# A change to a kernel

A Trainium2 kernel in raw Bass. Each change is traced through the code before it is run; then its result is given, and at the end why.

## The inputs

From the reference program:

~~~python
kernel_name = 'mk_decoder_preln_d1_seqx_r8_20c5a9'
~~~

The reference program's inputs, by name, type and shape:

~~~text
x: float32 [8, 128, 128]
ctx_1024: float32 [8, 128, 128]
L0_attn_Wq: float32 [128, 128]
L0_attn_Wk: float32 [128, 128]
L0_attn_Wv: float32 [128, 128]
L0_attn_Wo: float32 [128, 128]
L0_attn_log_c: float32 []
L0_attn_log_beta: float32 []
L0_xattn_igate_kernel: float32 [384, 4]
L0_xattn_igate_bias: float32 [4]
L0_xattn_fgate_kernel: float32 [384, 4]
L0_xattn_fgate_bias: float32 [4]
L0_xattn_outnorm_scale: float32 [128]
L0_ffn_router_w: float32 [8, 128]
L0_ffn_gate_w: float32 [8, 128, 256]
L0_ffn_gate_b: float32 [8, 256]
L0_ffn_up_w: float32 [8, 128, 256]
L0_ffn_up_b: float32 [8, 256]
L0_ffn_down_w: float32 [8, 256, 128]
L0_ffn_down_b: float32 [8, 128]
~~~

## The kernel

This version passes the check below. Parts that the changes do not touch are left out, as marked.

~~~python
import numpy as np
import concourse.bass as bass
from concourse import mybir
from contextlib import ExitStack
B, S, D = 8, 128, 128
NT = B * S
H, DH = 16, 8
XH, XD = 4, 32
E, F, FC = 8, 256, 2
CB = 4
NCH = B // CB
CT = CB * S
# ... lines 13 to 19 stand in the diff
          (22, 1): [("back", 0, 9)], (23, 1): [("late", 0), ("late", 1)], (24, 0): [("late", 2)],
          (24, 1): [("late", 3), ("late", 4), ("late", 5)], (25, 0): [("late", 6)],
          (25, 1): [("late", 7), ("late", 8)], (26, 1): [("late", 9), ("late", 10)], (27, 0): [("late", 11)],
          (27, 1): [("late", 12), ("late", 13), ("back", 1, 5)], (28, 1): [("back", 1, 6)],
          (29, 1): [("back", 1, 7)], (30, 1): [("back", 1, 8)], (36, 2): [("back", 1, 9)]}
PE_AT = {(13, 5): [("front", 0, 1), ("of_context", 0)], (14, 6): [("of_rows", 0)],
         (22, 1): [("back", 0, 8), ("outs", 6), ("back", 0, 9), ("outs", 7)], (28, 1): [("back", 1, 5)],
# ... lines 27 to 32 stand in the diff
NU = 2 * B
M0 = NU + 6
WS = 3
LOWS = 2 * NCH
# ... lines 37 to 42 stand in the diff
C_BLK = 128
C_CM = 256
C_NSEL = 320
C_COL = C_NSEL
(K_ONE, K_C, K_G1, K_G2, K_M3, K_M36, K_EPS, K_SEPS, K_R8, K_HALF, K_1, K_HEPS, K_EPSB) = range(13)
# ... lines 48 to 67 left out
def constants():
    c = np.zeros((128, C_TOT), np.float32)
    p = np.arange(128)
    d = p // 4 % DH
# ... lines 72 to 114 left out
def decoder_layer(nc, x, ctx, ctx_t, wq_t, wk_t, wv_t, wo_t, log_c, log_beta, gates_k, gates_b,
# ... lines 116 to 121 left out
    with es:
        def sb(name, shape, dt=fp32):
            return es.enter_context(nc.sbuf_tensor(name, shape, dt))
        def over(old, shape, dt=fp32, at=0):
            n = int(np.prod(shape[1:]))
            axes = " ".join("abcd"[:len(shape) - 1])
            flat = old[0:shape[0], at:at + n]
            flat = flat if dt == fp32 else flat.bitcast(dt)
            return flat.rearrange(f"p ({axes}) -> p {axes}", **dict(zip("abcd", shape[1:])))
        def sem(name):
            return es.enter_context(nc.semaphore(name))
        q_dram = nc.dram_tensor("q_split", [NP, 4, SLOTS, DH, 4, PT_], bf16, kind="Internal").ap()
        k_dram = nc.dram_tensor("k_split", [NP, SLOTS, 2, 2, DH, 4, PT_], bf16, kind="Internal").ap()
        n_dram = nc.dram_tensor("n_split", [NP, 2, 2, DH, 4, PT_], bf16, kind="Internal").ap()
# ... lines 136 to 139 left out
        headblk = cf[:, C_BLK:C_BLK + 128]
        col = lambda k, p=slice(0, 128): cf[p, C_COL + k:C_COL + k + 1]
# ... lines 142 to 153 left out
        vmean = sb("vmean", [128, NCH, CB, XH])
# ... lines 155 to 161 left out
        wgu = over(wgu_mem, [128, E, 2, F])
        gub = sb("gub", [128, 2, E * FC])
        db = sb("db", [E, D])
        bst = sb("bst", [128, 2, CB, 6])
        mv = sb("mv", [128, 2, CB, 2])
        rs = sb("rs", [128, 2, 5, CB])
# ... lines 168 to 174 stand in the diff
        w1 = over(wgu_mem, [128, 2, CT])
        wd = over(proj_mem, [128, E * FC, D])
        u0, u1 = (wgu_mem[:, n * CT:(n + 1) * CT].bitcast(bf16).rearrange("p (s t) -> p s t", s=2) for n in (2, 3))
        split_mem = sb("split_mem", [128, NCH * SLOTS * CT])
        split = [split_mem[:, n * SLOTS * CT:(n + 1) * SLOTS * CT].bitcast(bf16)
                 .rearrange("p (s n t) -> p s n t", s=2, n=SLOTS) for n in range(NCH)]
        ctxT = over(split_mem, [128, NT], at=2048)
        ksl = sb("ksl", [128, CT], bf16)
        nsl = sb("nsl", [128, NCH, CT], bf16)
        vab = sb("vab", [128, B, 2, 4, 72])
        sk_, sn_ = ([sb(f"{n}{k}", [128, 4 * PB, 2, S], bf16) for k in range(2)] for n in ("stk", "stn"))
        sq_ = [sb(f"stq{k}", [128, 4, PT_], bf16) for k in range(2)]
        dist_mem = sb("dist_mem", [128, 10 * UW])
        e2 = over(dist_mem, [128, 2, UW])
        l1 = over(dist_mem, [128, 2, UW], at=2 * UW)
        sqn = sb("sqn", [128, UW])
        wt = over(dist_mem, [128, 2, UW], at=4 * UW)
        da = over(dist_mem, [128, 2, UW], at=6 * UW)
        prod = over(dist_mem, [128, 2, UW], at=8 * UW)
# ... lines 194 to 202 left out
        pT = over(proj_mem, [128, 2, UW], at=4 * CT)
        o_sb = sb("o_sb", [128, H, DH + 1])
        o_rec = sb("o_rec", [128, H])
        o_n = sb("o_n", [128, PB, H, DH])
# ... lines 207 to 209 left out
        gpre = sb("gpre", [128, NCH, CB, 2 * XH])
        gf = sb("gf", [128, NCH, 4, CB * XH])
        runmax = sb("runmax", [80, NCH, S])
        tops = runmax[:, :, :].rearrange("p c s -> p (c s)").bitcast(bf16).rearrange("p (c s two) -> p c s two", c=NCH, two=2)[:, :, :, 1]
        rblk = sb("rblk", [80, XH, S], bf16)
        aT = sb("aT", [128, NCH, CB * XH])
        enm = sb("enm", [128, NCH, CB * XH])
        dT = over(split_mem, [128, 2, XH, S], at=4096)
        cT = over(split_mem, [128, 2, XH, S], at=5120)
        hs = over(split_mem, [128, CB, XH, XD + 1], at=3072)
        hden = sb("hden", [128, 5, CB * XH])
        hn = over(split_mem, [128, CB * XH, XD], at=6144)
        hq = over(split_mem, [128, CB * XH, XD], at=7168)
        hst = over(split_mem, [128, 8, CB * XH], at=3072 + CB * XH * (XD + 1))
# ... lines 224 to 229 left out
        wtsT = sb("wtsT", [E, CT])
        x3T = over(dist_mem, [128, NT])
# ... lines 232 to 235 left out
        sil = over(dist_mem, [128, 2, CT], at=3 * NT)
        hT = over(dist_mem, [128, 4, CT], at=4 * NT)
        yw = over(dist_mem, [128, CB, D], at=NT)
        P1 = es.enter_context(nc.psum_tensor("P1", [128, 2, 512], fp32))
        P2 = es.enter_context(nc.psum_tensor("P2", [128, 2, 512], fp32))
        P3 = es.enter_context(nc.psum_tensor("P3", [128, 2, 512], fp32))
# ... lines 242 to 248 stand in the diff
                 "x1_done gt_done causal_done nmT_full t_full pv_done oT_full wo_full g_full pre_done l1p_done "
                 "lf_done cs_full aT_done ar_full rm_done rx_done rt_full em_done enm_done ex_full dT_done cT_done hs_done hr_done lg_full "
                 "lg_done re_done rexp_done wts_done wT_full wT_done bias_full acc_done xhl_done w_ready "
                 "whi_done gu_full sil_done h_done y_full y_done added qk_full par_ln o_rec_done nm0_done nm1_done "
                 "qk2_full hh_full hvar_done xhi_done wg_done xblk_zero passed blk_done "
                 "zeroed zeroed_n v_spread").split()
        sm = {n: sem(n) for n in names}
# ... lines 256 to 261 stand in the diff
            def __init__(self, i, k):
                self.i, self.k = i, k
            def __add__(self, d):
                return At(self.i, self.k + d)
            def __sub__(self, d):
                return At(self.i, self.k - d)
            def there(self):
                return self.i is not None or 0 <= self.k < NU
            def n(self, more=0):
                v = self.k + more
                if self.i is None:
# ... lines 273 to 275 left out
            def batch(self, more=0):
                v = 2 * (self.k // 4) + (self.k % 2) + more
                if self.i is None:
# ... lines 279 to 283 left out
        def wait(eng, name, n):
            if n is None or (isinstance(n, int) and n <= 0):
                return
            eng.wait_ge(sm[name], n)
        def pass_waits(eng):
            eng.sem_inc(sm["passed"], 1)
        def steps(step, first, last):
            for s in range(first, last + 1):
# ... lines 292 to 299 left out
        NO = {(k, c): 2 * k + c for k in range(3) for c in range(NCH)}
        HG = (((0, 4),), ((0, 4),))
        MV = ("mv0_done", "mv1_done", "mv2_done")
        def chunk(t, c):
            return t[:, c * CB:(c + 1) * CB]
        def tok(t, c, b=None):
# ... lines 306 to 330 stand in the diff
                sp.dma_start(sn_[k][last, :, j, :], norms).then_inc(stack_in[k], 16)
        def joint_bank(t):
            return PO[:, 384:512] if t.k == NU - 1 else PM[:, 0:128]
        def top_bank(t):
            return P2[0:24, 1, 0:64] if t.k in (NU - 3, NU - 2, NU - 1) and t.i is None else PM[0:24, 0:64]
        def front_banks(c):
            return (P1[:, 0, :], P1[:, 1, :]) if c == 0 else (P3[:, 0, :], P3[:, 1, :])
        def rows_bank(c):
            return PM[:, :] if c == 0 else P3[:, 0, :]
        def exp_bank(m):
            return P1[:, m % 2, :] if m < CB else P3[:, 0, :]
        def qk_bank(m):
            return P2[:, 0, :] if m < CB else PM[:, :]
        def cross_bank(m):
            return (P2[:, 1, :], PM[:, :])[m % 2] if m < CB else P3[:, 1, :]
        def back_banks(c):
            return (P1[:, 0, :], P1[:, 1, :]) if c == 0 else (P3[:, 0, :], P3[:, 1, :])
        def router_banks(c):
            return (PO[:, :], PO[:, :]) if c == 0 else (P3[:, 0, :], P3[:, 1, :])
        def y_bank(z, b):
            if z < 2 * E - 1:
                return PO[:, b * D:(b + 1) * D]
            return (PM[:, 0:D], P3[:, 0, 0:D], P3[:, 1, 0:D], PO[:, 0:D])[b]
        @block.sync
        def _(sp):
# ... lines 356 to 358 left out
            sp.dma_start(wq_sb[:, :], wq_t).then_inc(sm["wqkv_in"], 16)
            sp.dma_start(wk_sb[:, :], wk_t).then_inc(sm["wqkv_in"], 16)
            sp.dma_start(wv_sb[:, :], wv_t).then_inc(sm["wqkv_in"], 16)
# ... lines 362 to 375 left out
            for k in range(2):
                for j in range(2):
                    ones = slice(j * HALF + 6 * DH + 3, j * HALF + 6 * DH + 6)
                    sp.dma_start(sn_[k][ones, :, j, :], stack_init).then_inc(sm["stack0"], 16)
            sp.wait_ge(sm["stack0"], 64)
            def store_q(n, done):
                sp.wait_ge(sm["qsplit_done"], n // 2 + 1)
                sp.wait_ge(sm["low_done"], n // 2 * 2 + 2)
                cols = slice(n % 2 * PT_, (n % 2 + 1) * PT_)
                for jk in range(4):
                    rows = slice(jk * 32, (jk + 1) * 32)
                    sp.dma_start(q_dram[n, jk].rearrange("s d g t -> (d g) s t"),
                                 split[n // 2][rows, 0, :, cols]).then_inc(done, 16)
            def store_kn(n, k_done, n_done=None):
                sp.wait_ge(sm["split_done"], n // 2 + 1)
                cols = slice(n % 2 * PT_, (n % 2 + 1) * PT_)
                sp.dma_start(k_dram[n].rearrange("s j k d g t -> (j k d g) s t"),
                             split[n // 2][:, 1, :, cols]).then_inc(k_done, 16)
                if n_done is None:
                    return
                sp.dma_start(n_dram[n].rearrange("j k d g t -> (j k d g) t"), nsl[:, n // 2, cols]).then_inc(n_done, 16)
            def next_stack(bp, k):
# ... lines 398 to 408 stand in the diff
            next_stack(1, 0)
            store_q(2, stored[2])
            store_kn(2, stored[2], stored[2])
            next_stack(1, 1)
            store_q(3, stored[3])
            store_kn(3, stored[3], stored[3])
# ... lines 415 to 421 left out
            for bp in range(3, NP):
                for k in range(2):
                    next_stack(bp, k)
# ... lines 425 to 437 left out
        def _(pool):
            link = linker(pool, "chain_p")
            pool.memset(eps_col[:, :], LN_EPS).then_inc(sm["init_done"], 1)
            for k in range(2):
                pool.memset(sn_[k][:, :, :, :].rearrange("p g j t -> p (g j t)").bitcast(fp32), 0.0).then_inc(sm["zeroed_n"], 1)
            link(pool.memset(vab[:, :, :, :, :], 0.0))
            for k in range(2):
                v4 = [vab[:, :, k, n, :].rearrange("p b (h n) -> p b h n", n=DH + 1) for n in range(4)]
# ... lines 446 to 452 left out
            pool.memset(ctx1[:, :, :, XD], 1.0).then_inc(sm["init_done"], 1)
# ... lines 454 to 457 left out
            for c in range(NCH):
                for s in range(2):
                    pool.wait_ge(sm["split_c"], 2 * c + s + 1)
                    first_mid, low = ((3, 5), (2, 0))[s]
                    pool.tensor_tensor(split[c][:, s, low, :], r1[:, s, :], split[c][:, s, first_mid, :],
                                       ALU.subtract).then_inc(sm["low_done"], 1)
            pool.wait_ge(sm["cf_in"], 16)
            def step(s):
                g = s - 1
                if g.there():
                    wait(pool, "dist_done", g.n(1))
                    row = dist[:, g.k % 4, :]
                    cm = cf[:, C_CM:C_CM + ST]
                    cm2 = cm.unsqueeze(1).broadcast_to([128, 2, ST])
                    ends = row[:, 256:512].rearrange("p (j n) -> p j n", j=2)[:, :, 64:128].rearrange("p j (q n) -> p j q n", q=2)
                    pool.tensor_tensor(ends, ends, cm.unsqueeze(1).unsqueeze(1).broadcast_to([128, 2, 2, ST]), ALU.add)
                    for strip in (3, 1):
                        end = strip_of(row, strip)[:, :, strip * ST:(strip + 1) * ST]
# ... lines 476 to 484 left out
            def blocks(c):
                pool.wait_ge(sm["xblk_zero"], 16 * (c + 1))
                pool.wait_ge(sm["xT_done"], NO[1, c] + 1)
                for h in range(XH):
                    r = slice(h * XD, (h + 1) * XD)
                    link(pool.tensor_copy(xblk[c][r, :, h, :], tok(xT, c)[r, :].rearrange("p (b s) -> p b s", b=CB)))
                pool.sem_inc(sm["blk_done"], 1)
            def centre(c):
                pool.wait_ge(sm["ctx_in"], 32)
                pool.wait_ge(sm["vmean_done"], c + 1)
# ... lines 495 to 501 stand in the diff
                    pool.tensor_copy(v4[1][0:96, :, :, 0:DH], v4[0][0:96, :, :, 0:DH])
                    last = pool.tensor_copy(v4[3][0:HALF, :, 0:8:2, 0:DH], v4[0][0:HALF, :, 0:8:2, 0:DH])
                last.then_inc(sm["v_spread"], 1)
            for s in range(-1, NU + 1):
# ... lines 506 to 511 left out
            def prepare(z):
# ... lines 513 to 520 left out
                pool.tensor_tensor(lo, w, hi, ALU.subtract).then_inc(sm["w_ready"], 1)
# ... lines 522 to 536 left out
        def _(act):
            link = linker(act, "chain_a")
            A = act.activation
            act.preload_act_table_set("natural_log_exp_and_others")
            def parameters():
                act.wait_ge(sm["cf_in"], 16)
                act.wait_ge(sm["par_in"], 32)
                link(A(par_w[:, 0, :], par[:, :], ACT.Abs))
                link(A(par_w[:, 1, :], par_w[:, 0, :], ACT.Exp, scale=-1.0))
                A(par_w[:, 2, :], par_w[:, 1, :], ACT.Ln, bias=col(K_1)).then_inc(sm["par_ln"], 1)
            def rstd_start(n, var, eps, done, before, store):
                act.wait_ge(sm[before], n)
                link(A(store[0], var, ACT.Ln, bias=eps))
                A(store[1], store[0], ACT.Exp, scale=-0.5).then_inc(sm[done], 1)
            def norm_rstd(k, c):
                n = NO[k, c]
                wait(act, "xn_done", CB * (n - 1))
                rstd_start(CB * (c + 1), mv[:, n % 2, :, 1], eps_col[:, :], "r0_done", MV[k],
                           (rs[:, n % 2, 0, :], rs[:, n % 2, 1, :]))
# ... lines 556 to 575 stand in the diff
                act.wait_ge(sm["coef_done"], 1)
                wait(act, "split_done", c)
                for s in range(2):
                    act.wait_ge(sm["nrm_full"], 2 * c + s + 1)
# ... lines 580 to 598 stand in the diff
                wait(act, "t_full", t.n(1))
                wait(act, "pv_done", t.n(-1))
                if t.k == 0:
                    act.wait_ge(sm["low_done"], LOWS)
                    act.wait_ge(sm["split_done"], LOWS // 2)
                A(pT[:, t.k % 2, :], P3f, ACT.Exp, scale=nbeta[:, :]).then_inc(sm["pT_done"], 1)
            def outputs(x):
                act.wait_ge(sm["oT_full"], x.batch(1))
                wait(act, "wo_full", x.batch())
                A(oT[:, :], joint_bank(x), ACT.Copy).then_inc(sm["oT_done"], 1)
            def log_product(s):
                wait(act, "prod_done", s.n(1))
                wait(act, "ds_done", s.n())
                A(lp[:, :], prod[:, s.k % 2, :], ACT.Ln, scale=16.0).then_inc(sm["lp_done"], 1)
            def tops_taken(t):
                wait(act, "nmT_full", t.n(1))
                wait(act, "t_full", t.n())
                A(shift[0:24, :], top_bank(t).bitcast(bf16), ACT.Copy).then_inc(sm["shift_done"], 1)
            def distance(s):
                wait(act, "lp_done", s.n(1))
                wait(act, "t_full", s.n(-3))
                A(dist[:, s.k % 4, :], lp[:, :], ACT.Exp, scale=0.5).then_inc(sm["ds_done"], 1)
            def step(s):
# ... lines 622 to 624 left out
                if u.there():
# ... lines 626 to 628 left out
                    A(e2[:, p, :], P1f, ACT.Relu).then_inc(sm["e2_done"], 1)
                if u.there():
                    wait(act, "e2_done", u.n(1))
                    wait(act, "da_done", u.n(-1))
                    A(l1[:, p, :], e2[:, p, :], ACT.Ln, scale=LN_SHIFT, bias=LN_SHIFT * ATT_EPS).then_inc(sm["l1_done"], 1)
# ... lines 634 to 640 left out
                if u.there():
                    wait(act, "n1_full", u.n(1))
                    wait(act, "wt_done", u.n())
                    A(sqn[:, :], P2f, ACT.Square, scale=8 ** -0.5, bias=8 ** -0.5).then_inc(sm["sqn_done"], 1)
# ... lines 645 to 648 left out
                if u.there():
                    wait(act, "sqn_done", u.n(1))
                    wait(act, "prod_done", u.n(-1))
                    A(wt[:, p, :], sqn[:, :], ACT.Square, bias=0.5).then_inc(sm["wt_done"], 1)
# ... lines 653 to 660 left out
            def front(c, k):
# ... lines 662 to 665 left out
                if k == 2:
                    act.wait_ge(sm["tr_full"], n + 1)
                    A(tok(xT, c), rows_bank(c), ACT.Copy).then_inc(sm["xT_done"], 1)
                if k == 3:
# ... lines 670 to 672 left out
                    A(f[0], f[0], ACT.Ln, bias=1.0).then_inc(sm["l1p_done"], 1)
                if k == 4:
                    act.wait_ge(sm["em_done"], c + 1)
                    A(enm[:, c, :], gf[:, c, 3, :], ACT.Exp, scale=-1.0).then_inc(sm["enm_done"], 1)
            def rows(m):
# ... lines 678 to 684 left out
            def outs(m):
                act.wait_ge(sm["hh_full"], m + 1)
                if m == CB:
                    act.wait_ge(sm["hvar_done"], 1)
                    act.wait_ge(sm["hn_done"], 1)
                heads = cross_bank(m)[:, 0:132].rearrange("p (h n) -> p h n", h=XH)
                A(hs[:, m % CB, :, :], heads, ACT.Copy)
                A(hq[:, m % CB * XH:(m % CB + 1) * XH, :], heads[:, :, 0:XD], ACT.Square).then_inc(sm["hs_done"], 1)
            def back(c, k):
# ... lines 694 to 699 left out
                if k == 6:
                    evacuate_xT(n, back_banks(c)[0], tok(x3T, c))
                    act.wait_ge(sm["xT_done"], n + 1)
                    A(tok(xhi, c), tok(x3T, c), ACT.Copy).then_inc(sm["xhi_done"], 1)
                if k == 7:
                    act.wait_ge(sm["re_done"], c + 1)
                    e = rt[:, 2, :, :] if c == 0 else PM[:, 228:388].rearrange("p (k b e) -> p k b e", b=CB, e=E)[:, 2, :, :]
                    A(e, rt[:, 1, :, :], ACT.Exp).then_inc(sm["rexp_done"], 1)
                if k == 8:
                    act.wait_ge(sm["wT_full"], c + 1)
                    wait(act, "bias_full", c)
                    A(wtsT[:, :], router_banks(c)[0][0:E, :], ACT.Copy).then_inc(sm["wT_done"], 1)
            def silu(z):
                for f in range(FC):
# ... lines 714 to 716 left out
                    A(sil[:, f, :], (P1, P2)[f][:, 0, :], ACT.Silu, bias=gub[:, 0, one:one + 1]).then_inc(sm["sil_done"], 1)
# ... lines 718 to 772 left out
        def _(dve):
# ... lines 774 to 776 left out
            V.memset(sk_[1][:, :, :, :], 0.0).then_inc(sm["zeroed"], 1)
# ... lines 778 to 791 left out
            def root_seed(var, eps, t, half, r):
# ... lines 793 to 796 left out
                link(V.tensor_scalar(r.bitcast(i32), t.bitcast(i32), -1, 0x5F3759DF, ALU.mult, ALU.add))
            def root_step(t, half, r, to=None):
                link(V.tensor_tensor(t, half, r, ALU.mult))
                link(V.tensor_tensor(t, t, r, ALU.mult))
                link(V.scalar_tensor_tensor(r if to is None else to, t, 1.5, r, ALU.add, ALU.mult))
# ... lines 802 to 808 left out
            def norm_rows(n, src, c):
                p = n % 2
                if n != NO[2, 1]:
                    dve.wait_ge(sm["r0_done"], n + 1)
                    refine(mv[:, p, :, 1], LN_EPS, rs[:, p, 1, :], rs[:, p, 2, :], rs[:, p, 4, :])
                wait(dve, "tr_full", n)
                for b in range(CB):
                    V.tensor_scalar(xn[:, b, :], src[:, c * CB + b, :], mv[:, p, b, 0:1], rs[:, p, 4, b:b + 1],
                                    ALU.subtract, ALU.mult).then_inc(sm["xn_done"], 1)
            for c in range(NCH):
# ... lines 819 to 824 left out
            V.tensor_copy(wg[:, 2 * XH:], cf[:, C_MEAN:C_MEAN + XH])
            V.tensor_tensor(wg[:, 0:2 * XH], wg_raw[:, 1, :], wg_raw[:, 2, :], ALU.add).then_inc(sm["wg_done"], 1)
            for c in range(NCH):
                for s in range(2):
# ... lines 829 to 837 stand in the diff
                    dve.wait_ge(sm["wn_done"], 2 * c + s + 1)
                    link(V.scalar_tensor_tensor(w1[:, s, :], u0[:, s, :], col(K_G1), wn[:, s, :], ALU.mult, ALU.add))
                    link(V.tensor_copy(u1[:, s, :], w1[:, s, :]))
                    dst = split[c][:, 0, 6, :] if s == 0 else ksl[:, :]
                    last = V.scalar_tensor_tensor(dst, u1[:, s, :], col(K_G2), w1[:, s, :], ALU.mult, ALU.add)
                    if s == 0:
                        last.then_inc(sm["qsplit_done"], 1)
                    else:
                        link(last)
                V.tensor_scalar(split[c][:, 1, 7, :], ksl[:, :], col(K_M3), None, ALU.mult)
                V.tensor_scalar(nsl[:, c, :], ksl[:, :], col(K_M36), None, ALU.mult).then_inc(sm["split_done"], 1)
            def at(s, place):
                stages = dict(front=front, back=back, stat=stat, late=late)
                for stage, *which in DVE_AT.get((s, place), ()):
                    stages[stage](*which)
            def taken(t):
# ... lines 854 to 857 left out
                o = PO[:, bl * 144:(bl + 1) * 144].rearrange("p (h n) -> p h n", n=DH + 1)
                V.tensor_copy(o_sb[:, :, :], o).then_inc(sm["o_copied"], 1)
            def inverted(t):
                dve.wait_ge(sm["o_copied"], t.batch(1))
                V.reciprocal(o_rec[:, :], o_sb[:, :, DH]).then_inc(sm["o_rec_done"], 1)
            def divided(t):
                dve.wait_ge(sm["o_rec_done"], t.batch(1))
                V.tensor_tensor(o_n[:, t.k % 2, :, :], o_sb[:, :, 0:DH],
                                o_rec[:, :].unsqueeze(2).broadcast_to([128, H, DH]), ALU.mult).then_inc(sm["o_done"], 1)
# ... lines 867 to 871 left out
            def far_argument(s):
# ... lines 873 to 876 left out
                V.scalar_tensor_tensor(da[:, p, :], l1[:, p, :], 2.0, P2f, ALU.mult, ALU.add).then_inc(sm["da_done"], 1)
# ... lines 878 to 883 left out
            def product(s):
# ... lines 885 to 887 left out
                V.scalar_tensor_tensor(prod[:, p, :], e2[:, p, :], ATT_EPS, wt[:, p, :], ALU.add,
                                       ALU.mult).then_inc(sm["prod_done"], 1)
# ... lines 890 to 895 left out
            def lowest(low, part):
# ... lines 897 to 904 left out
                if part == 1:
                    wait(dve, "nm0_done", low.n(1))
                    V.tensor_tensor(nm[:, low.k % 2, 1, :], nm[:, low.k % 2, 0, :], nm_top[:, low.k % 2, 0:8],
                                    ALU.subtract).then_inc(sm["nm1_done"], 1)
                if part == 2:
                    wait(dve, "nm1_done", low.n(1))
                    V.tensor_tensor(nm[:, low.k % 2, 2, :], nm[:, low.k % 2, 1, :], nm_top[:, low.k % 2, 8:16],
                                    ALU.subtract).then_inc(sm["nm_done"], 1)
# ... lines 913 to 951 left out
            def stat(b):
# ... lines 953 to 955 left out
                V.bn_aggr(mv[:, p, b % CB, :], bst[:, p, b % CB, :]).then_inc(sm["mv1_done"], 1)
            def front(c, k):
# ... lines 958 to 975 left out
                if k == 4:
                    dve.wait_ge(sm["l1p_done"], c + 1)
                    V.tensor_tensor(gf[:, c, 2, :], gf[:, c, 1, :], gf[:, c, 0, :], ALU.subtract).then_inc(sm["lf_done"], 1)
                if k == 5:
                    dve.wait_ge(sm["cs_full"], c + 1)
                    V.tensor_copy(gf[:, c, 1, :], G[:, 48:64])
                    V.tensor_tensor(aT[:, c, :].rearrange("p (b h) -> p b h", b=CB), gpre[:, c, :, 0:XH],
                                    G[:, 48:64].rearrange("p (b h) -> p b h", b=CB), ALU.subtract).then_inc(sm["aT_done"], 1)
                if k == 6:
# ... lines 985 to 987 left out
                    V.tensor_tensor_scan(runmax[0:CB * XH, c, :], R, one, -3e38, ALU.max, ALU.mult).then_inc(sm["rm_done"], 1)
# ... lines 989 to 994 left out
                    V.tensor_tensor(rblk[:, :, :], tops[:, c, :].unsqueeze(1).broadcast_to(full),
                                    cb[0:80, B_HEAD:B_HEAD + XH].unsqueeze(2).broadcast_to(full), ALU.mult).then_inc(sm["rx_done"], 1)
# ... lines 997 to 999 left out
            def rows(m):
# ... lines 1001 to 1003 left out
                V.scalar_tensor_tensor(cT[:, m % 2].rearrange("p h s -> p (h s)"), qk_bank(m), XD ** -0.5,
                                       dT[:, m % 2].rearrange("p h s -> p (h s)"), ALU.mult,
                                       ALU.mult).then_inc(sm["cT_done"], 1)
# ... lines 1007 to 1017 left out
            def denominator(c, g):
                den, st, gain = scratch(c)
                b0, b1, some, _ = group(c, g)
# ... lines 1021 to 1027 left out
            def variance(c, g):
                den, st, gain = scratch(c)
                b0, b1, some, _ = group(c, g)
                link(V.tensor_reduce(st[:, 5, some], hq[:, some, :], AX.X, ALU.add))
                link(V.scalar_tensor_tensor(st[:, 5, some], st[:, 5, some], 1.0 / XD, hden[:, 2, some], ALU.mult, ALU.mult))
                V.tensor_tensor(st[:, 2, some], st[:, 5, some], hden[:, 2, some], ALU.mult).then_inc(sm["hvar_done"], 1)
            def gained(c, g):
                den, st, gain = scratch(c)
                b0, b1, some, _ = group(c, g)
                dve.wait_ge(sm["hs_done"], CB * c + b1)
                V.tensor_tensor(gain[:, some, :].rearrange("p (b h) n -> p b h n", h=XH), hs[:, b0:b1, :, 0:XD],
                                scale_row[:, :].rearrange("p (h n) -> p h n", h=XH).unsqueeze(1).broadcast_to([128, b1 - b0, XH, XD]),
                                ALU.mult).then_inc(sm["hn_done"], 1)
            def head_root(c, g):
                b0, b1, some, _ = group(c, g)
# ... lines 1043 to 1048 left out
            def normed(c, g):
                den, st, gain = scratch(c)
                b0, b1, some, count = group(c, g)
                dve.wait_ge(sm["hn_done"], count)
                link(V.tensor_tensor(gain[:, some, :], gain[:, some, :],
                                     hst[:, 7, some].unsqueeze(2).broadcast_to([128, (b1 - b0) * XH, XD]), ALU.mult))
            def joined(c, g):
                den, st, gain = scratch(c)
                b0, b1, some, _ = group(c, g)
                t = slice(c * CB + b0, c * CB + b1)
                link(V.tensor_tensor(x2[:, t, :], x1[:, t, :], gain[:, some, :].rearrange("p (b h) n -> p b (h n)", h=XH), ALU.add))
            def second_stats(c, g):
                b0, b1, _, _ = group(c, g)
# ... lines 1062 to 1083 left out
            def late(k):
# ... lines 1085 to 1103 left out
                if k == 10:
                    dve.wait_ge(sm["mv2_done"], 2 * CB)
# ... lines 1106 to 1108 left out
            def back(c, k):
# ... lines 1110 to 1113 left out
                if k == 6:
                    dve.wait_ge(sm["xhi_done"], c + 1)
                    V.tensor_tensor(tok(xlo, c), tok(x3T, c), tok(xhi, c), ALU.subtract).then_inc(sm["xhl_done"], 1)
# ... lines 1117 to 1128 left out
                if k == 8:
# ... lines 1130 to 1141 left out
                    V.tensor_tensor(chunk(wts, c), route[4][:, :, :], rsum[:, 3, :].unsqueeze(2).broadcast_to(all_), ALU.mult).then_inc(sm["wts_done"], 1)
# ... lines 1143 to 1148 left out
            def hidden(z):
                for f in range(FC):
# ... lines 1151 to 1153 left out
                    V.scalar_tensor_tensor(hT[:, z % 2 * 2 + f, :], (P1, P2)[f][:, 1, :], gub[:, 1, one:one + 1],
                                           sil[:, f, :], ALU.add, ALU.mult).then_inc(sm["h_done"], 1)
# ... lines 1156 to 1175 left out
            def tail():
# ... lines 1177 to 1222 left out
                front(1, 6)
                head(0, 0, 0)
                front(1, 7)
                head(0, 0, 1)
                head(0, 0, 2)
                rows(4)
# ... lines 1229 to 1232 left out
                rows(5)
                back(0, 5)
                rows(6)
                back(0, 6)
                rows(7)
                back(0, 7)
                back(0, 8)
# ... lines 1240 to 1249 left out
        def _(pe):
            def mm(out_, lhsT, rhs, start=True, stop=True, **more):
                return nc.tensor.matmul(out_, lhsT, rhs, start=start, stop=stop, **more)
            def transpose_rows(n, P):
                for b in range(CB):
# ... lines 1255 to 1281 stand in the diff
            def scores(u, P, right, done):
                k, bl = u.k % 4 // 2, u.k % 2
                for strip in (3, 2, 1, 0):
                    for g in range(4):
                        q = sq_[k][:, g, bl * S + strip * ST:bl * S + (strip + 1) * ST]
# ... lines 1287 to 1295 stand in the diff
                    stages[stage](*which)
            def projected(t):
                pe.wait_ge(sm["oT_done"], t.batch(1))
                mm(joint_bank(t), oT[:, :], wo_sb[:, :]).then_inc(sm["wo_full"], 1)
            def values(t):
# ... lines 1301 to 1306 left out
                out_ = PO[:, bl * 144:(bl + 1) * 144]
                for g in range(4):
                    for n in (0, 2, 4, 1, 3):
                        w = pT[:, t.k % 2, n * S + g * ST:n * S + (g + 1) * ST]
                        first = 2 * (4 * k + g)
                        if n == 4:
                            last = mm(out_[ST:2 * ST, first * 9:first * 9 + 18], w, vab[:, b, k, 3, g * 18:(g + 1) * 18])
                            continue
                        for strip, j, _ in BLOCKS[n]:
                            of = {3: 0, 2: 1, 0: 2}[strip]
                            at_ = (first + j) * 9
                            last = mm(out_[strip * ST:(strip + 1) * ST, at_:at_ + 9], w,
                                      vab[:, b, k, of, (2 * g + j) * 9:(2 * g + j + 1) * 9])
                last.then_inc(sm["pv_done"], 1)
            def maxima(t):
                wait(pe, "nm_done", t.n(1))
                wait(pe, "shift_done", t.n())
                if t.k == NU - 4:
                    pe.wait_ge(sm["xT_done"], NO[1, 0] + 1)
# ... lines 1326 to 1328 left out
                    x_ = t - 3
                    if x_.ends_batch():
                        wait(pe, "x1_done", x_.batch(1))
                mm(top_bank(t).bitcast(bf16), nm_top[:, t.k % 2, :], ident_b,
                   is_transpose=True).then_inc(sm["nmT_full"], 1)
# ... lines 1334 to 1339 stand in the diff
                    strip, j, _ = block[0]
                    c1, c2 = B_SEL + 2 * strip + j, B_SEL2 + (n - 2) * S
                    pick = cb[:, c1:c1 + 1].to_broadcast([128, S]) if len(block) == 1 else cb[:, c2:c2 + S]
                    last = mm(to, pick, shift[:, :], start=False)
                last.then_inc(sm["t_full"], 1)
            def joined(t):
# ... lines 1346 to 1351 left out
                mm(joint_bank(t), o_n[:, t.k % 2, :, :].rearrange("p h n -> p (h n)"), ident, is_transpose=True).then_inc(sm["oT_full"], 1)
            def step(s):
                k_ = s.k
                u = s + 1
                if u.there():
# ... lines 1357 to 1370 stand in the diff
                if t.ends_batch():
                    projected(t)
                t = s - 3
                if t.there():
# ... lines 1375 to 1384 left out
            pe.wait_ge(sm["init_done"], 2)
# ... lines 1386 to 1388 left out
            def of_context(c):
# ... lines 1390 to 1392 left out
                for b in range(CB):
                    last = mm(G[:, b * 3 * XH:(b + 1) * 3 * XH], tok(ctxT, c, b), wg[:, :])
                last.then_inc(sm["gc_full"], 1)
            def of_rows(c):
                G = front_banks(c)[1]
                pe.wait_ge(sm["xT_done"], NO[1, c] + 1)
                if c == 1:
                    pe.wait_ge(sm["vmean_done"], c + 1)
                for b in range(CB):
                    last = mm(G[:, 96 + b * 2 * XH:96 + (b + 1) * 2 * XH], tok(xT, c, b), wg_raw[:, 0, :])
# ... lines 1403 to 1406 left out
            def front(c, k):
# ... lines 1408 to 1410 left out
                if k == 3:
                    pe.wait_ge(sm["lf_done"], c + 1)
                    mm(G[:, 48:64], tri[:, :], gf[:, c, 2, :]).then_inc(sm["cs_full"], 1)
                if k == 4:
                    pe.wait_ge(sm["aT_done"], c + 1)
                    mm(Z[0:CB * XH, 0:S], aT[:, c, :], ident, is_transpose=True).then_inc(sm["ar_full"], 1)
                if k == 5:
                    pe.wait_ge(sm["rm_done"], c + 1)
                    mm(G[:, 64:80], runmax[0:CB * XH, c, :], ident[0:CB * XH, 0:CB * XH], is_transpose=True).then_inc(sm["rt_full"], 1)
# ... lines 1420 to 1434 left out
            def qk(m):
# ... lines 1436 to 1443 left out
                mm(qk_bank(m), tok(ctxT, c, b), xblk[c][:, b].rearrange("p h s -> p (h s)")).then_inc(sm["qk2_full"], 1)
            def outs(m):
# ... lines 1446 to 1454 left out
            def back(c, k):
# ... lines 1456 to 1460 left out
                if k == 6:
                    pe.wait_ge(sm["xT_done"], NO[2, c] + 1)
# ... lines 1463 to 1478 left out
            def gate_up(z):
                c = z // E
                pe.wait_ge(sm["w_ready"], z + 1)
                if z == 0:
                    pe.wait_ge(sm["exp_in"], 48)
                    pe.wait_ge(sm["lg_done"], 1)
                    pe.wait_ge(sm["xT_done"], NO[2, 0] + 1)
# ... lines 1486 to 1608 left out
~~~

## The check

Each version is built for the chip and then run in the instruction-level simulator with its race detector on. The run must end, and the outputs must be finite and agree with the reference within bounds. A version can fail by a data race, a semaphore race, a deadlock, NaN or inf, wrong values, a read of memory that it has not written, or a refusal by the build. The simulator fills memory that was never written with NaN and refuses most reads of bytes that still belong to an earlier tile.

## Change 1, to the kernel above

~~~diff
--- before.py
+++ after.py
@@ -13,7 +13,7 @@
 PB = 2
 NP = B // PB
 PT_ = PB * S
-ACT_AT = {(13, 1): [("front", 0, 0)], (14, 2): [("front", 0, 2)], (22, 1): [("back", 0, 8), ("outs", 6)], (22, 2): [("outs", 7)],
+ACT_AT = {(0, 1): [("copy_values", 1, 0)], (1, 1): [("copy_values", 1, 1)], (13, 1): [("front", 0, 0)], (14, 2): [("front", 0, 2)], (22, 1): [("back", 0, 8), ("outs", 6)], (22, 2): [("outs", 7)],
           (28, 1): [("back", 1, 6)], (29, 2): [("back", 1, 7)], (32, 1): [("back", 1, 8)]}
 DVE_AT = {(9, 5): [("stat", 0)], (10, 4): [("stat", 1)], (12, 4): [("stat", 2)], (13, 3): [("stat", 3)],
           (13, 7): [("front", 0, 1)],
@@ -27,6 +27,7 @@
          (29, 1): [("back", 1, 6)], (32, 1): [("back", 1, 8)], (36, 2): [("back", 1, 9)]}
 POOL_BLOCKS = 1
 WAIT_BIAS = 13
+WARM_UP = (8, 1)
 WARM = (3, 5)
 LAST_STEP = 14
 HALF = S // 2
@@ -37,6 +38,7 @@
 UW = 640
 ST = S // 4
 SLOTS = 8
+EARLY_Q, EARLY_K = 6, 7
 LN_EPS, ATT_EPS, HEAD_EPS = 1e-5, 1e-8, 1e-6
 FAR = 1e30
 C_ID = 0
@@ -168,7 +170,6 @@
         xn = sb("xn", [128, CB, D])
         xT = sb("xT", [128, NT])
         proj_mem = sb("proj_mem", [128, 8 * CT])
-        qkf = over(proj_mem, [128, 2, CT])
         qk_sq = over(proj_mem, [128, 2, CT], at=2 * CT)
         wn = over(proj_mem, [128, 2, CT], at=4 * CT)
         r1 = over(proj_mem, [128, 2, CT], at=6 * CT)
@@ -242,7 +243,7 @@
         PO = es.enter_context(nc.psum_tensor("PO", [128, 512], fp32))
         PM = es.enter_context(nc.psum_tensor("PM", [128, 512], fp32))
         names = ("cf_in par_in cb_in wqkv_in misc_in ctx_in exp_in stack0 out_done qsplit_done "
-                 "q0_stored k0_stored hn_done mv0_done mv1_done mv2_done r0_done xn_done tr_full xT_done v_full nrm_full qkf_done "
+                 "q0_stored k0_stored hn_done mv0_done mv1_done mv2_done r0_done xn_done tr_full xT_done v_full nrm_full first_done "
                  "sq_done v_done wn_done split_b split_c split_done low_done centred vmean_done gc_full coef_done init_done chain_a "
                  "chain_d chain_p d2_full n1_full e2_done l1_done sqn_done wt_done lp_done ds_done pT_done "
                  "shift_done oT_done ge_done da_done sel_done prod_done dist_done nm_done o_copied o_done "
@@ -256,6 +257,7 @@
         x_in = [sem(f"x_in{c}") for c in range(NCH)]
         stored = [sem(f"stored{p}") for p in range(NP)]
         stack_in = [sem(f"stack_in{k}") for k in range(2)]
+        parts_in = [sem(f"parts_in{k}") for k in range(2)]
         P1f, P2f, P3f = (P[:, :, :].rearrange("p a n -> p (a n)")[:, 0:UW] for P in (P1, P2, P3))
         block = es.enter_context(nc.Block())
         class At:
@@ -306,25 +308,15 @@
             return t[:, c * CT:(c + 1) * CT] if b is None else t[:, c * CT + b * S:c * CT + (b + 1) * S]
         def wide(t, *shape):
             return t.broadcast_to(list(shape))
-        def load_stack(sp, bp, k, first=False):
+        def load_stack(sp, bp, k):
             n = bass.ds(bp, 1)
             half = [slice(j * HALF, (j + 1) * HALF) for j in range(2)]
-            if first:
-                for j in range(2):
-                    rows = slice((2 * j + k) * 32, (2 * j + k + 1) * 32)
-                    last = slice(j * HALF + HALF - DH, (j + 1) * HALF)
-                    sp.dma_start(sn_[k][last, :, j, :], nsl[rows, 0, 0:PT_].rearrange("p (b t) -> p b t", t=S)).then_inc(stack_in[k], 16)
-                sp.wait_ge(sm["q0_stored"], 64)
             for j in range(2):
                 q = q_dram[n, 2 * j + k].rearrange("a s d g t -> (a s d) (g t)")
                 sp.dma_start(sq_[k][half[j], :, :].rearrange("p g t -> p (g t)"), q).then_inc(stack_in[k], 16)
-            if first:
-                sp.wait_ge(sm["k0_stored"], 16)
             for j in range(2):
                 keys = k_dram[n, :, j, k].rearrange("a s d g (b t) -> (a s) d (g b) t", t=S)
                 sp.dma_start(sk_[k][half[j], :, j, :], keys).then_inc(stack_in[k], 16)
-            if first:
-                return
             for j in range(2):
                 last = slice(j * HALF + HALF - DH, (j + 1) * HALF)
                 norms = n_dram[n, j, k].rearrange("a d g (b t) -> (a d) (g b) t", t=S)
@@ -398,11 +390,49 @@
                 sp.wait_ge(sm["d2_full"], bp * 4 + (2 * k - 2))
                 sp.wait_ge(sm["n1_full"], bp * 4 + (2 * k - 2))
                 load_stack(sp, bp, k)
-            store_q(0, sm["q0_stored"])
-            store_kn(0, sm["k0_stored"])
+            def q_slot(k, slot):
+                for j in range(2):
+                    rows, to = slice((2 * j + k) * 32, (2 * j + k + 1) * 32), j * HALF + slot * DH
+                    sp.dma_start(sq_[k][to:to + DH, :, :], split[0][rows, 0, slot, 0:PT_]).then_inc(parts_in[k], 16)
+            def last_keys(k):
+                for j in range(2):
+                    rows = slice((2 * j + k) * 32, (2 * j + k + 1) * 32)
+                    last = slice(j * HALF + HALF - DH, (j + 1) * HALF)
+                    for t, row in ((sk_, split[0][rows, 1, SLOTS - 1, 0:PT_]), (sn_, nsl[rows, 0, 0:PT_])):
+                        sp.dma_start(t[k][last, :, j, :], row.rearrange("p (b t) -> p b t", t=S)).then_inc(parts_in[k], 16)
+            def early_queries(k):
+                for j in range(2):
+                    q = q_dram[0, 2 * j + k, 0:EARLY_Q].rearrange("s d g t -> (s d) (g t)")
+                    to = slice(j * HALF, j * HALF + EARLY_Q * DH)
+                    sp.dma_start(sq_[k][to, :, :].rearrange("p g t -> p (g t)"), q).then_inc(stack_in[k], 16)
+            def early_keys(k):
+                for j in range(2):
+                    keys = k_dram[0, 0:EARLY_K, j, k].rearrange("s d g (b t) -> s d (g b) t", t=S)
+                    to = slice(j * HALF, j * HALF + EARLY_K * DH)
+                    sp.dma_start(sk_[k][to, :, j, :], keys).then_inc(stack_in[k], 16)
+            sp.wait_ge(sm["low_done"], 1)
+            for jk in range(4):
+                rows = slice(jk * 32, (jk + 1) * 32)
+                sp.dma_start(q_dram[0, jk, 0:EARLY_Q].rearrange("s d g t -> (d g) s t"),
+                             split[0][rows, 0, 0:EARLY_Q, 0:PT_]).then_inc(sm["q0_stored"], 16)
+            for k in range(2):
+                q_slot(k, SLOTS - 1)
+            sp.wait_ge(sm["low_done"], 2)
+            sp.dma_start(k_dram[0, 0:EARLY_K].rearrange("s j k d g t -> (j k d g) s t"),
+                         split[0][:, 1, 0:EARLY_K, 0:PT_]).then_inc(sm["k0_stored"], 16)
+            sp.wait_ge(sm["q0_stored"], 64)
+            for k in range(2):
+                early_queries(k)
+            sp.wait_ge(sm["qsplit_done"], 1)
+            for k in range(2):
+                q_slot(k, EARLY_Q)
             sp.wait_ge(sm["zeroed"], 1)
-            for k in range(2):
-                load_stack(sp, 0, k, first=True)
+            sp.wait_ge(sm["k0_stored"], 16)
+            early_keys(0)
+            sp.wait_ge(sm["split_done"], 1)
+            last_keys(0)
+            early_keys(1)
+            last_keys(1)
             store_q(1, stored[1])
             store_kn(1, stored[1], stored[1])
             sp.wait_ge(stored[1], 96)
@@ -495,7 +525,7 @@
                 pool.tensor_tensor(chunk(ctx1, c)[:, :, :, 0:XD], chunk(ctx_sb, c).rearrange("p b (h d) -> p b h d", h=XH),
                                    vmean[:, c, :, :].unsqueeze(3).broadcast_to([128, CB, XH, XD]), ALU.add).then_inc(sm["centred"], 1)
             def spread(c):
-                pool.wait_ge(sm["v_done"], c + 1)
+                pool.wait_ge(sm["v_done"], 2 * c + 2)
                 rows = slice(c * CB, (c + 1) * CB)
                 for k in range(2):
                     v4 = [vab[:, rows, k, n, :].rearrange("p b (h n) -> p b h n", n=DH + 1) for n in range(4)]
@@ -556,20 +586,28 @@
             def evacuate_xT(n, src, dst):
                 act.wait_ge(sm["tr_full"], n + 1)
                 A(dst, src, ACT.Copy).then_inc(sm["xT_done"], 1)
+            def copy_values(c, k):
+                act.wait_ge(sm["v_full"], c + 1)
+                v4 = [vab[:, c * CB:(c + 1) * CB, k, n, :].rearrange("p b (h n) -> p b h n", n=DH + 1) for n in range(4)]
+                A(v4[0][:, :, :, 0:DH], P3[:, 0, :].rearrange("p (b k h n) -> p b k h n", b=CB, k=2, h=8)[:, :, k, :, :],
+                  ACT.Copy)
+                A(v4[2][96:128, :, :, 0:DH],
+                  PO[96:128, :].rearrange("p (b k h n) -> p b k h n", b=CB, k=2, h=8)[:, :, k, :, :], ACT.Copy)
+                A(v4[3][HALF:128, :, 1:8:2, 0:DH],
+                  P3[HALF:128, 1, 0:256].rearrange("p (b k h n) -> p b k h n", b=CB, k=2, h=4)[:, :, k, :, :],
+                  ACT.Copy).then_inc(sm["v_done"], 1)
             act.wait_ge(sm["init_done"], 1)
             norm_rstd(0, 0)
             parameters()
             evacuate_xT(NO[0, 0], PM[:, :], tok(xT, 0))
             norm_rstd(0, 1)
             for c in range(NCH):
-                wait(act, "split_b", 2 * c)
                 wait(act, "nrm_full", 2 * c)
                 for s in range(2):
                     act.wait_ge(sm["qk_full"], 2 * c + s + 1)
                     sign = 1.0 if s == 0 else -2.0
                     A(split[c][:, s, 0:3, :] if s == 0 else split[c][:, s, 1:6:2, :],
-                      P1[:, s, :].unsqueeze(1).broadcast_to([128, 3, CT]), ACT.Copy, scale=sign)
-                    A(qkf[:, s, :], P1[:, s, :], ACT.Copy, scale=sign).then_inc(sm["qkf_done"], 1)
+                      P1[:, s, :].unsqueeze(1).broadcast_to([128, 3, CT]), ACT.Copy, scale=sign).then_inc(sm["first_done"], 1)
                     A(qk_sq[:, s, :], P1[:, s, :], ACT.Square).then_inc(sm["sq_done"], 1)
                 if c == 0:
                     evacuate_xT(NO[0, 1], PM[:, :], tok(xT, 1))
@@ -580,19 +618,12 @@
                     bias = {} if s == 0 else {"bias": col(K_C)}
                     A(u0[:, s, :], P2[:, s, :], ACT.Identity, scale=coef[:, :], **bias)
                     A(wn[:, s, :], P2[:, s, :], ACT.Identity, scale=coef[:, :], **bias).then_inc(sm["wn_done"], 1)
-                act.wait_ge(sm["v_full"], c + 1)
-                act.wait_ge(sm["init_done"], 2)
-                for k in range(2):
-                    v4 = [vab[:, c * CB:(c + 1) * CB, k, n, :].rearrange("p b (h n) -> p b h n", n=DH + 1) for n in range(4)]
-                    A(v4[0][:, :, :, 0:DH], P3[:, 0, :].rearrange("p (b k h n) -> p b k h n", b=CB, k=2, h=8)[:, :, k, :, :],
-                      ACT.Copy)
-                    A(v4[2][96:128, :, :, 0:DH],
-                      PO[96:128, :].rearrange("p (b k h n) -> p b k h n", b=CB, k=2, h=8)[:, :, k, :, :], ACT.Copy)
-                    last = A(v4[3][HALF:128, :, 1:8:2, 0:DH],
-                             P3[HALF:128, 1, 0:256].rearrange("p (b k h n) -> p b k h n", b=CB, k=2, h=4)[:, :, k, :, :], ACT.Copy)
-                last.then_inc(sm["v_done"], 1)
+                if c == 0:
+                    act.wait_ge(sm["init_done"], 2)
+                    for k in range(2):
+                        copy_values(c, k)
             def at(s, place):
-                stages = dict(front=front, outs=outs, back=back)
+                stages = dict(front=front, outs=outs, back=back, copy_values=copy_values)
                 for stage, *which in ACT_AT.get((s, place), ()):
                     stages[stage](*which)
             def exponent(t):
@@ -829,9 +860,10 @@
                     sp_ = split[c][:, s]
                     first = sp_[:, s, :]
                     mid = sp_[:, 3:5, :] if s == 0 else sp_[:, 2:5:2, :]
-                    dve.wait_ge(sm["qkf_done"], 2 * c + s + 1)
+                    dve.wait_ge(sm["first_done"], 2 * c + s + 1)
                     wait(dve, "low_done", 2 * c)
-                    V.tensor_tensor(r1[:, s, :], qkf[:, s, :], first, ALU.subtract).then_inc(sm["split_b"], 1)
+                    V.scalar_tensor_tensor(r1[:, s, :], P1[:, s, :], 1.0 if s == 0 else -2.0, first, ALU.mult,
+                                           ALU.subtract).then_inc(sm["split_b"], 1)
                     dve.wait_ge(sm["split_b"], 2 * c + s + 1)
                     V.tensor_copy(mid, r1[:, s, :].unsqueeze(1).broadcast_to([128, 2, CT])).then_inc(sm["split_c"], 1)
                 for s in range(2):
@@ -1255,27 +1287,34 @@
                     pe.wait_ge(sm["xn_done"], CB * n + b + 1)
                     last = mm(P[:, b * S:(b + 1) * S], xn[:, b, :], ident, is_transpose=True)
                 last.then_inc(sm["tr_full"], 1)
+            def warm_up(n):
+                for _ in range(n):
+                    mm(PO[:, :], sk_[0][:, 0, 0, :], sk_[1][:, 0:2, :, :].rearrange("p g j t -> p (g j t)"))
+            pe.wait_ge(sm["zeroed"], 1)
+            warm_up(WARM_UP[0])
             pe.wait_ge(sm["cf_in"], 16)
-            pe.wait_ge(sm["wqkv_in"], 48)
             others = wv_sb[:, :].rearrange("p (m q n) -> p m q n", m=8, q=2)[:, :, 1, :]
             for c in range(NCH):
                 if c == 0:
                     transpose_rows(NO[0, 0], PM)
+                    warm_up(WARM_UP[1])
+                    pe.wait_ge(sm["wqkv_in"], 48)
                 pe.wait_ge(sm["xT_done"], NO[0, c] + 1)
                 for s, w in enumerate((wq_sb, wk_sb)):
                     wait(pe, "sq_done", 2 * c)
+                    wait(pe, "split_b", 2 * c)
                     mm(P1[:, s, :], w[:, :], tok(xT, c)).then_inc(sm["qk_full"], 1)
                 if c == 0:
                     transpose_rows(NO[0, 1], PM)
-                wait(pe, "v_done", c)
+                wait(pe, "wn_done", 2 * c)
+                for s in range(2):
+                    pe.wait_ge(sm["sq_done"], 2 * c + s + 1)
+                    mm(P2[:, s, :], headblk, qk_sq[:, s, :]).then_inc(sm["nrm_full"], 1)
+                wait(pe, "v_done", 2 * c)
                 for b in range(CB):
                     mm(P3[:, 0, b * S:(b + 1) * S], tok(xT, c, b), wv_sb[:, :])
                 for b in range(CB):
                     mm(P3[HALF:128, 1, b * 64:(b + 1) * 64], tok(xT, c, b)[:, 0:HALF], others)
-                wait(pe, "wn_done", 2 * c)
-                for s in range(2):
-                    pe.wait_ge(sm["sq_done"], 2 * c + s + 1)
-                    mm(P2[:, s, :], headblk, qk_sq[:, s, :]).then_inc(sm["nrm_full"], 1)
                 for b in range(CB):
                     last = mm(PO[96:128, b * S:(b + 1) * S], tok(xT, c, b)[:, 0:ST], wv_sb[:, :])
                 last.then_inc(sm["v_full"], 1)
@@ -1287,9 +1326,8 @@
                         keys = right[k][:, g * PB + bl, :, 0:(strip + 1) * ST]
                         last = mm(strip_of(P[g * ST:(g + 1) * ST, :], strip), q, keys)
                 last.then_inc(sm[done], 1)
-            def pair_count(u, each):
-                m = (u.k // 4 + 1) * each
-                return m if u.i is None else u.i * each + m
+            def pair_count(u):
+                return 64 + u.k // 4 * 96
             def at(s, place):
                 stages = dict(front=front, of_context=of_context, of_rows=of_rows, outs=outs, back=back)
                 for stage, *which in PE_AT.get((s, place), ()):
@@ -1334,6 +1372,8 @@
             def turned(t):
                 wait(pe, "shift_done", t.n(1))
                 wait(pe, "pT_done", t.n())
+                if t.k == 0:
+                    pe.wait_ge(sm["v_done"], 2 * NCH)
                 for n, block in enumerate(BLOCKS):
                     to = P3f[:, n * S:(n + 1) * S]
                     mm(to, dist[:, t.k % 4, n * S:(n + 1) * S], ident, stop=False, is_transpose=True)
@@ -1357,14 +1397,20 @@
                     wait(pe, "sel_done", u.n())
                     wait(pe, "wn_done", 4)
                     k = u.k % 4 // 2
-                    pe.wait_ge(stack_in[k], pair_count(u, 96))
+                    pe.wait_ge(stack_in[k], pair_count(u))
+                    if u.k < 4:
+                        pe.wait_ge(parts_in[k], 128)
                     pass_waits(pe)
                     scores(u, P2f, sn_, "n1_full")
                 u = s + 2
                 if u.there():
                     wait(pe, "e2_done", u.n())
+                    if u.k == 0:
+                        pe.wait_ge(sm["split_b"], LOWS)
                     k = u.k % 4 // 2
-                    pe.wait_ge(stack_in[k], pair_count(u, 96))
+                    pe.wait_ge(stack_in[k], pair_count(u))
+                    if u.k < 4:
+                        pe.wait_ge(parts_in[k], 128)
                     pass_waits(pe)
                     scores(u, P1f, sk_, "d2_full")
                 t = s - 5
~~~

### Trace

1. The hunks, in order.
   - ACT_AT gains `copy_values` at steps (0,1) and (1,1).
   - New constants: `WARM_UP`, `EARLY_Q=6`, `EARLY_K=7`.
   - `qkf` is removed from `proj_mem`.
   - Semaphore `qkf_done` becomes `first_done`, and `parts_in[0..1]` is new.
   - `load_stack` loses its `first` form. SP now builds pair 0 from four new helpers.
   - `spread` waits `v_done` 2c+2.
   - ACT drops the qkf copy and defers the value copies of c=1.
   - DVE forms r1 directly from P1.
   - PE adds warm-up matmuls to PO, reorders the norm and value matmuls, and adds waits in `turned` and `step`.
   - `pair_count` becomes `64 + u.k // 4 * 96`.

2. Are the early query slots written when SP stores them? ACT writes q slots 0:3 and DVE writes mid slots 3:5. Pool, with `((3, 5), (2, 0))[s]`, writes slot 5 for s=0 after `split_c`. `low_done`≥1 therefore covers slots 0..5, which is `EARLY_Q`. Slot 6 is the `qsplit_done` write, and `q_slot(k, EARLY_Q)` waits for it. Slot 7 is a constant whose writer is in omitted lines, so that cannot be settled here.

3. Are the early key slots written? ACT writes 1, 3, 5, DVE writes 2, 4, and Pool writes 0, all under `low_done`≥2. Slot 6 has no printed per-chunk writer, so it too is an initial constant from omitted lines. Slot 7 is written with `K_M3`; `last_keys` sends it after `split_done`≥1, along with `nsl`. The early store covers 0:7 and leaves slot 7 out, which is consistent.

4. Do the semaphore totals agree? `parts_in[k]` receives q_slot(7) 2×16, q_slot(6) 2×16 and last_keys 4×16. That is 128, the value PE waits for.
   - `stack_in[k]` receives 32 from queries and 32 from keys, hence 64. Later pairs add six DMAs, 96 each, so pair 1 needs 160 and pair 3 needs 352, as `pair_count` gives.
   - Could pair 1 raise `stack_in[0]` before the 64 is complete? `next_stack(1,0)` waits `d2_full`≥2 and `n1_full`≥2, so PE has already passed those waits for units 0 and 1. For k=1 the bound is 4, with the same result.
   - DRAM reads follow `q0_stored` 64 and `k0_stored` 16, both full totals. The Trainium skill's DMA page says only the full count means landed, and that is what is waited for.

5. Do the DMA shapes match? `q_slot` writes [8,4,256] from [32,256]: 8192 elements each, row order d*4+g on both sides. `last_keys` writes [8,8,128] from [32,2,128], again equal. `early_keys` gives source [7,8,8,128] and destination 56 rows of [8,128]. Partition bases j*64+slot*8 end at 64 and 128, within range.

6. Does anything overwrite split[0] under the direct DMAs? split[0] is floats 0..4095 of `split_mem`. Key slot 7 lies at 3840..4095. `ctxT` is 2048..3071, `hs` 3072..3599 and `hst` 3600..3727. Query slots 6 and 7 lie at 1536..2047. None of the printed overlays meets these new sources.

7. Does the direct P1 read order correctly with PE? For c=1, PE waits `sq_done` 2 and the new `split_b` 2 before rewriting P1. The attention scores into P1f wait `split_b`≥LOWS=4 at u.k=0, and PE has already waited for all four `sq_done`. Write against read is closed. r1 reuse keeps `low_done` 2c against Pool. `qk_sq` reuse keeps `nrm_full` 2c; the dropped ACT wait on `split_b` guarded only qkf.

8. Is the new DVE operand legal? There is one PSUM fp32 input, one SBUF bf16 input and an immediate, written to SBUF. P1·1.0−first and P1·(−2.0)−first equal the old residuals.

9. Can ACT and DVE meet in a P1 bank? `first_done` fires on the split copy, then ACT runs `A(qk_sq[:, s, :], P1[:, s, :], ACT.Square)` while DVE reads the same bank. Nothing printed orders these two reads. The Trainium skill's PSUM page warns that even two reads by different engines in one bank and quadrant collide on silicon. Byte-wise no write is involved, so no ordinary data race exists. Whether the check flags read against read is not shown. The unchanged code also shares PO between engines: `taken` copies one 144-column half on DVE while PE fills the other, though omitted waits may separate them. This stays an open risk.

10. Do the value copies close? `v_done` is 2 after c=0 and 4 after c=1. PE's c=1 value matmuls wait 2, and `spread(c)` waits 2c+2. The c=1 data stays in P3 and PO into ACT steps 0 and 1; `turned` at t.k=0 waits 4 before writing P3f. PO is written by `values`, after `turned` and its 4. The ones and zeros of `vab` were waited by `init_done` 2 before c=0, earlier on ACT.

11. Is there a cycle? PE c=0 now does norms, then values. ACT does wn, then waits `v_full` 1, then copies. PE c=1 norms need `sq_done` 3 and 4, which ACT issues after those copies; they need only c=0's `v_full`. At ACT step 0, `v_full` 2 comes from PE's prologue. Pool's `spread(1)` needs ACT steps 0 and 1; its call line is omitted. No printed dependency of those ACT steps on a Pool step appears.

12. Do the warm-up matmuls read defined bytes? They wait `zeroed`, raised on the sk_[1] memset; the sk_[0] memset is in omitted DVE lines, yet SP relies on the same count for both. The rhs is 2·2·128=512 columns, one PO bank, with start=True. Overwrite of sk_ by `early_keys` waits `k0_stored`, which descends through `low_done`, `split_c`, `first_done` and `qk_full` from a later matmul. The Trainium skill's TensorE page has matmuls complete in program order, so the reads are over. PO is later rewritten by PE itself with start=True.

13. Is the `wqkv_in` move safe? It still precedes the first use of wq_sb; transposes need only `cf_in`. `pair_count` drops `u.i`; the printed step tables are static and reach every step by number, so `i` is None there.

14. Weighing: counts, slots and reuse all close. The riskiest access is DVE's read of P1, closed against PE by `split_b`; its overlap with ACT's Square is the remaining doubt, followed by the omitted constants and the `spread` placement. A pass is the likelier outcome.

Verdict before the run: it passes the check (chance of passing: 73 in 100).

### Result

The version failed with a data race.

~~~text
PsumBankConflict: PSUM bank conflict (core 0): DVE READ(P1) and the earlier Activation READ(P1) both use PSUM bank 0, partitions 0-31, and nothing orders them: the earlier instruction is Activation instruction #10 and engine DVE is only synchronized with Activation instructions through #9.
Prior Instruction I-542 : ACT Activation out=[dt.float32@proj_mem_set+1024:[[4096, 128], [1, 512]]] in=[dt.float32@P1_set:[[1024, 128], [1, 512]], 0, 1, 0] func=ActivationFunctionType.Square  update:S[sq_done]++1
Current Instruction I-1364 : DVE TensorScalarPtr wait:S[first_done]>=1 out=[dt.float32@proj_mem_set+3072:[[4096, 128], [1, 512]]] in=[dt.float32@P1_set:[[1024, 128], [1, 512]], 1, dt.bfloat16@split_mem_set:[[16384, 128], [1, 512]]] op0=AluOpType.mult reverse0=False op1=AluOpType.subtract reverse1=False apply_transpose=False is_tensor_scalar_addr=False is_scalar_tensor_tensor=True is_tensor_tensor_scan=False negate_second_output=False  update:S[split_b]++1
~~~

## Trying a fix

Step 9 found it. Activation #10 is the `Square` of P1 bank 0; DVE's `scalar_tensor_tensor` waits `first_done`>=1, raised by #9. The repair must make DVE wait for `sq_done`, which `Square` raises. That one loop line serves both `s` and both chunks.

~~~diff
--- before.py
+++ after.py
@@ -862,4 +862,5 @@
                     mid = sp_[:, 3:5, :] if s == 0 else sp_[:, 2:5:2, :]
                     dve.wait_ge(sm["first_done"], 2 * c + s + 1)
+                    dve.wait_ge(sm["sq_done"], 2 * c + s + 1)
                     wait(dve, "low_done", 2 * c)
                     V.scalar_tensor_tensor(r1[:, s, :], P1[:, s, :], 1.0 if s == 0 else -2.0, first, ALU.mult,
~~~

`sq_done` rises once per `s` and chunk, so 2c+s+1 names exactly the `Square` of the bank that DVE reads next. No cycle forms: that `Square` needs `qk_full`, and PE asks only for the previous chunk's `split_b`. The other bank may still be in use, which is allowed. The remaining risk is a second fault hidden behind this one, such as the left-out placement of `spread` or the early stack loads; a pass is likelier. Chance of passing: 77 in 100.

The patched version passed the check.

The run confirms that the added wait closes the conflict and that no other fault hid behind it in the check; the patched version was not run on a chip. It cures the fault, giving up only the overlap of the two reads of one bank. "The repair must make DVE wait for `sq_done`" is too strong: issuing the `Square` before the copy that raises `first_done` would also give the order.

## Why change 1 failed

The PSUM page that step 9 cites decides the case: two engines on one bank and quadrant must be ordered, reads against reads included. Before the change DVE formed `r1` from `qkf` in SBUF, so at this place ACT alone of the two readers touched P1. The page measured ScalarE-read with VectorE-read raising `PSUM_COLLISION` on trn2 with mostly wrong data, so on a chip the results would be at risk if the two overlap in time.

The trace in hindsight. Step 9 found the exact pair, quoted the Square line and cited the page's rule on two reads, then left it as an open risk: "no ordinary data race exists. Whether the check flags read against read is not shown." A PSUM conflict needs no write, and the result reports this one as a data race. The place of `.then_inc(sm["first_done"], 1)`, one line before the Square, showed the missing order before the run. The step also leaned on PO in the unchanged code, whose waits it had not traced; that could excuse nothing.

Step 14 then called DVE's P1 read "closed against PE" and forecast a pass, although the ACT overlap was still open.

Step 7's "The dropped ACT wait on `split_b` guarded only qkf" holds for the printed lines, and its orders against PE stand. Step 13's claim that the step tables prove `i` is None is inference, since the code kept a branch for `i`; the patched version keeps the new `pair_count` and passes, so it caused no failure there.

To carry over. When a change makes a second engine access a PSUM bank directly, check that every access of another engine to the same bank and quadrant, reads included, is ordered before it or after it. A semaphore raised by one instruction does not order a later access of the same engine before the waiter.
